# A change to a kernel

A Trainium2 kernel in raw Bass for eight cores. Each change is traced through the code before it is run; then its result is given, and at the end why.

## The inputs

From the reference program:

~~~python
kernel_name = 'mk_seq_postln_d1_jaxref_1024_c1c411'
~~~

The reference program's inputs, by name, type and shape, before any split over the cores:

~~~text
L0_attn_hidden_states: float32 [4, 4096, 1024]
L0_attn_Wq: float32 [256, 1024]
L0_attn_Wk: float32 [256, 1024]
L0_attn_Wv: float32 [1024, 1024]
L0_attn_Wo: float32 [1024, 1024]
L0_attn_gamma: float32 [16]
L0_attn_beta: float32 [16]
L0_ffn_Wp1: float32 [1024, 128]
L0_ffn_bp1: float32 [128]
L0_ffn_Wp2: float32 [128, 8]
L0_ffn_bp2: float32 [8]
L0_ffn_W1: float32 [8, 1024, 2048]
L0_ffn_b1: float32 [8, 2048]
L0_ffn_W2: float32 [8, 2048, 1024]
L0_ffn_b2: float32 [8, 1024]
L0_ffn_Wo: float32 [1024, 1024]
L0_ffn_bo: float32 [1024]
~~~

## The kernel

This version passes the check below. Parts that the changes do not touch are left out, as marked.

~~~python
import numpy as np
import concourse.bass as bass
import concourse.mybir as mybir
from concourse.bass_utils import run_bass_kernel_spmd
from contextlib import ExitStack
F32 = mybir.dt.float32
BF16 = mybir.dt.bfloat16
I32 = mybir.dt.int32
AF = mybir.ActivationFunctionType
ALU = mybir.AluOpType
AX = mybir.AxisListType
B, T, D = 4, 4096, 1024
H, FD, HD = 16, 16, 64
F = 2048
E = 8
NAV = 128
EPS_LN = 1e-5
EPS_Z = 1e-10
NO = 16
NX = 6
VW = 65
POS = [4 * ((c // 2) % 4) + 2 * (c // 8) + c % 2 for c in range(H)]
HEAD = [POS.index(p) for p in range(H)]
# ... lines 24 to 26 left out
T_ORDER = [("kq", 0), ("qfT", 0), ("qfT", 1), ("kq", 1), ("rt", 0)]
for _i in range(NO):
    T_ORDER += [("kq", _i + 2)] if _i + 2 < NO else []
    T_ORDER += [("oT", _i)]
    T_ORDER += [("qfT", 2 * _i + 2)] if _i + 1 < NO else []
    T_ORDER += [("rt", {1: 2, 2: 4, 3: 6}[_i])] if _i in (1, 2, 3) else []
    T_ORDER += [("qfT", 2 * _i + 3)] if _i + 1 < NO else []
    T_ORDER += [("rt", {0: 1, 1: 3, 2: 5}[_i])] if _i in (0, 1, 2) else []
    T_ORDER += [("x1T", _i - 12)] if _i >= 12 else []
T_AT = {u: n for n, u in enumerate(T_ORDER)}
NT = len(T_ORDER)
def p_o(i, half):
    return half if i == 0 else 3 * i + 1 + half
def p_wo(i):
    return 3 * i + 6 if i < NO - 1 else 49
def p_out(i):
    return 50 + i
def g_h(st, ft):
    return 28 * st + ft
def g_x1T(st, tc):
    return 28 * st + 16 + tc
def g_r(st, dt):
    return 28 * st + (20 if st < 3 else 16) + dt
SEMS = ("iota setup cst wo wo2_0 wo2_1 qf_last one wkc wqc qk_ps v_ps st_ps sq var std cr v kf pre pre8 stot "
        "sfree qf8 eo eoz xlb t_ps t s_ps s p_ps p qf mask var1 std1 rstd1 x1 wp rt1 rt2 rt3 rt4 rt5 idx bias "
        "w2 g_ps g bo xb var2 std2 y st0 st1 m0 wk0 wk1 wk2 wk3 wq0 wq1 wq2 wq3 wv0 wv1 wv2 wv3 "
        "x0 x1b x2 x3 x4 x5 xr0 xr1 xr2 w1").split()
def build_nc():
    nc = bass.Bass("TRN2", target_bir_lowering=False)
    d = {}
    for name, shape in [
        ("xo", [NO, 128, 1024]), ("xw", [NO, 128, 1024]), ("xres", [T // 2, D]), ("xl", [128, 8]),
        ("cmask", [1, 1]), ("wq", [128, 2048]), ("wk", [128, 2048]), ("wv", [128, 8192]), ("wo", [128, 8192]),
        ("gamma", [1, FD]), ("beta", [1, FD]),
        ("wp1", [128, 1024]), ("bp1", [128, 1]), ("wp2", [NAV, E]), ("bp2", [1, E]),
        ("W1", [E * 1024, F]), ("W2", [E * F, D]), ("b1", [E * 128, 16]), ("b2", [E * 128, 8]),
        ("wo2", [128, 8192]), ("bo", [1, D]),
    ]:
        d[name] = nc.dram_tensor(name, shape, F32, kind="ExternalInput").ap()
    out_h = nc.dram_tensor("out", [T // 2, D], F32, kind="ExternalOutput").ap()
    with ExitStack() as stack:
        en = stack.enter_context
        WP = en(nc.sbuf_tensor("wproj", [128, 18432], BF16))
        WO = en(nc.sbuf_tensor("wo_h", [128, 8192], BF16))
        VX = en(nc.sbuf_tensor("vx", [128, NO * 1040], BF16))
        XN = en(nc.sbuf_tensor("xn", [128, NO * 768], BF16))
        PRE = en(nc.sbuf_tensor("pre", [128, NO * 1300], BF16))
        FQ = en(nc.sbuf_tensor("feat", [128, 2 * 2176], BF16))
        QFT = en(nc.sbuf_tensor("qfT", [128, 2 * 2048], BF16))
        KQ = en(nc.sbuf_tensor("kq", [128, 2 * 896], BF16))
        ATT = en(nc.sbuf_tensor("att", [128, 2 * 2048], BF16))
        XR = en(nc.sbuf_tensor("xr", [128, 3 * 1024], F32))
        OSB = en(nc.sbuf_tensor("osb", [128, 2 * 1024], BF16))
        OT0 = en(nc.sbuf_tensor("oT", [128, 1024], BF16))
        X1T = en(nc.sbuf_tensor("x1T", [128, 4096], BF16))
        CF = en(nc.sbuf_tensor("cf", [128, C_N], F32))
        ident = en(nc.sbuf_tensor("ident", [128, 128], BF16))
        one = en(nc.sbuf_tensor("one", [128, 1], BF16))
        io = en(nc.sbuf_tensor("io", [128, 48], I32))
        tmp = en(nc.sbuf_tensor("tmp", [128, 64], F32))
        st = en(nc.sbuf_tensor("st", [128, 128], F32))
        rtf = en(nc.sbuf_tensor("rtf", [128, 256], F32))
        rtb = en(nc.sbuf_tensor("rtb", [128, 48], BF16))
        idx = en(nc.sbuf_tensor("idx", [128, 32], I32))
        p01 = en(nc.psum_tensor("p01", [128, 1024], F32))
        p23 = en(nc.psum_tensor("p23", [128, 1024], F32))
        p45 = en(nc.psum_tensor("p45", [128, 1024], F32))
        p67 = en(nc.psum_tensor("p67", [128, 1024], F32))
        s = {nm: en(nc.semaphore("s_" + nm)) for nm in SEMS}
        blk = en(nc.Block())
        wqk3 = WP[:, 0:4096].rearrange("p (k n) -> p k n", n=512)
        wv3 = WP[:, 4096:12288].rearrange("p (k n) -> p k n", n=1024)
        xt = [WP[:, 12288 + 1024 * i:12288 + 1024 * (i + 1)] for i in range(NX)]
        W1E = WP[:, 0:16384]
        HSB = WO
# ... lines 102 to 104 left out
        OT = [OT0[:], XN[:, 9728:10752]]
        xe = [XN[:, 10752 + 512 * i:10752 + 512 * (i + 1)] for i in range(2)]
        qx = [XN[:, 8960 + 384 * i:8960 + 384 * (i + 1)] for i in range(2)]
        pre = [PRE[:, 1300 * i:1300 * (i + 1)] for i in range(NO)]
        wstage = [PRE[:, 0:4096].bitcast(F32), PRE[:, 4096:8192].bitcast(F32)]
        W2E = PRE[:, 0:16384]
        WO2 = XN[:, 0:8192]
        RT = XN[:, 8192:12288]
        kf = [FQ[:, 2176 * i:2176 * (i + 1)] for i in range(2)]
        XB = FQ[:, 0:4096].bitcast(F32)
        soth = QFT[:, 0:2600].bitcast(F32)
        YO = QFT[:, 0:4096].bitcast(F32)
        sqb = ATT[:, 0:1024].bitcast(F32)
        crb = ATT[:, 1024:2048].bitcast(F32)
        cgb = ATT[:, 2048:2560]
        qfl = XR[0:1, 2048:3072].bitcast(BF16)
        WP1 = WP[:, 16384:18432].bitcast(F32)
        qfl8 = OSB[0:1, 0:128]
        xnl = OSB[0:1, 128:512]
        stf = X1T[:, 0:2600].bitcast(F32)
        STOT = X1T[:, 2600:3900]
        olast = OSB[0:1, 1024:2048]
        iod = X1T[:, 0:256].bitcast(I32)
        att = [ATT[:, 2048 * i:2048 * (i + 1)] for i in range(2)]
        BO = OSB[:, 0:2048].bitcast(F32)
        xr = [XR[:, 1024 * i:1024 * (i + 1)] for i in range(3)]
        kT = [KQ[:, 896 * i:896 * i + 256] for i in range(2)]
        qeo = [KQ[:, 896 * i + 256:896 * i + 768] for i in range(2)]
        qf8T = [KQ[:, 896 * i + 768:896 * i + 896] for i in range(2)]
        gam = CF[:, C_GB:C_GB + 16]
        bet = CF[:, C_GB + 16:C_GB + 32]
        mask8 = CF[:, C_M8:C_M8 + 260]
        onesf = CF[:, C_ONE:C_ONE + 128]
        qkb = [p23[:, 512:1024], p45[:, 0:512]]
        vb = [p45[:, 512:1024], p67[:, 0:512], p67[:, 512:1024]]
        sthi = p23[:, 0:390]
        pp = [p01, p23]
        sb = [p45[:, 0:512], p45[:, 512:1024]]
        tb = [p67[:, 0:512], p67[:, 512:1024]]
        gb = sb + tb
        xsem = [s[n] for n in ("x0", "x1b", "x2", "x3", "x4", "x5")]
        def stcol(pos):
            return p01[:, (pos // 7) * 512 + (pos % 7) * 65:][:, 0:65] if pos < 14 else sthi[:, (pos - 14) * 65:][:, 0:65]
        def window(a, off, dims):
            return bass.AP(a.tensor, a.offset + off, [[a.ap[0][0], a.ap[0][1]]] + dims)
        @blk.gpsimd
        def _(eng):
# ... lines 152 to 156 left out
            def load_x(ci):
                if ci >= NX:
                    eng.wait_ge(s["v_ps"], 2 * (ci - NX) + 2)
                src = d["xo"][ci] if ci < NO else d["xw"][ci - NO]
                eng.dma_start(xt[ci % NX], src).then_inc(xsem[ci % NX], 16)
            def own_rows(j):
                eng.wait_ge(s["pre"], j + 1)
                if j == 0:
                    eng.wait_ge(s["setup"], 1)
                eng.tensor_tensor(pre[j][:, 1040:1300], pre[j][:, 1040:1300], mask8, ALU.mult).then_inc(s["pre8"], 1)
            eng.memset(XN[:, 10752:11776], 0.0).then_inc(s["eoz"], 1)
            load_x(0)
# ... lines 169 to 179 left out
            def even_odd(i):
                x4 = xe[i % 2].rearrange("p (b a g f) -> p b a g f", a=2, g=8, f=16)
                q4 = xn[i][:, 0:256].rearrange("p (b g f) -> p b g f", g=8, f=16)
                if i >= 2:
                    eng.wait_ge(s["t_ps"], T_AT["kq", i - 2] + 1)
                if i == 0:
                    eng.wait_ge(s["kf"], 2 * NO)
                for a in range(2):
                    ins = eng.tensor_copy(x4[:, :, a, a::2, :], q4[:, :, a::2, :])
                ins.then_inc(s["eo"], 1)
            def masks(i, u0):
                for u in (u0, u0 + 1):
                    eng.wait_ge(s["s"], 4 * i + u + 1)
                    a4 = att[i % 2][:, 512 * u:512 * (u + 1)]
                    eng.affine_select(a4, a4, pattern=[[0, 4], [1, 128]], compare_op=ALU.is_ge, fill=0.0,
                                      base=0, channel_multiplier=-1).then_inc(s["mask"], 1)
            def load_w1(k):
                eng.indirect_dma_start(W1E[:, 2048 * k:2048 * (k + 1)], None, d["W1"],
                                       bass.IndirectOffsetOnAxis(ap=idx[:, k:k + 1], axis=0)).then_inc(s["w1"], 16)
            def load_w2(f):
                eng.wait_ge(s["p_ps"], p_o((2048 * (f + 1) - 1) // 2600, 1) + 1)
                eng.indirect_dma_start(W2E[:, 1024 * f:1024 * (f + 1)], None, d["W2"],
                                       bass.IndirectOffsetOnAxis(ap=idx[:, 8 + f:9 + f], axis=0)).then_inc(s["w2"], 16)
            eng.wait_ge(s["eoz"], 1)
            even_odd(0)
# ... lines 205 to 208 left out
            for i in range(NO):
# ... lines 210 to 214 left out
                if i == 4:
                    eng.wait_ge(s["idx"], 1)
                    eng.indirect_dma_start(CF[:, C_B1:C_B1 + 16], None, d["b1"],
                                           bass.IndirectOffsetOnAxis(ap=idx[:, 24:25], axis=0)).then_inc(s["bias"], 16)
                    eng.indirect_dma_start(CF[:, C_B2:C_B2 + 8], None, d["b2"],
                                           bass.IndirectOffsetOnAxis(ap=idx[:, 24:25], axis=0)).then_inc(s["bias"], 16)
                if 4 <= i < 8:
                    load_w1(2 * i - 8)
                    load_w1(2 * i - 7)
                if i in (9, 10, 11, 12):
                    for f in range(3 * (i - 9), 3 * (i - 9) + 3):
                        load_w2(f)
                if i == 13:
                    for f in range(12, 14):
                        load_w2(f)
                if i == 14:
                    for f in range(14, 16):
                        load_w2(f)
                    eng.wait_ge(s["t_ps"], T_AT["kq", 10] + 1)
                    eng.dma_start(WO2[:, 0:4096], d["wo2"][:, 0:4096]).then_inc(s["wo2_0"], 16)
                    eng.dma_start(WO2[:, 4096:8192], d["wo2"][:, 4096:8192]).then_inc(s["wo2_1"], 16)
            eng.wait_ge(s["bo"], 1)
            for i in range(NO):
                eng.wait_ge(s["x1"], i + 1)
                if i >= 2:
                    eng.wait_ge(s["var2"], i - 1)
                eng.tensor_tensor(XB[:, 1024 * (i % 2):1024 * (i % 2 + 1)], vx[i][:, 0:1024], BO,
                                  ALU.add).then_inc(s["xb"], 1)
        @blk.sync
        def _(eng):
            for j in range(4):
                eng.dma_start(wstage[0][:, 512 * j:512 * (j + 1)],
                              d["wk"][:, 512 * j:512 * (j + 1)]).then_inc(s["wk%d" % j], 16)
            for off, nm, n in ((C_GB, "gamma", 16), (C_GB + 16, "beta", 16), (C_M, "cmask", 1), (C_BP2, "bp2", 8)):
                eng.dma_start(CF[:, off:off + n], d[nm].broadcast_to([128, n])).then_inc(s["cst"], 16)
            for off, nm, n in ((C_XL, "xl", 8), (C_WP2, "wp2", 8), (C_BP1, "bp1", 1)):
                eng.dma_start(CF[:, off:off + n], d[nm]).then_inc(s["cst"], 16)
            for j in range(4):
                eng.dma_start(wstage[1][:, 512 * j:512 * (j + 1)],
                              d["wq"][:, 512 * j:512 * (j + 1)]).then_inc(s["wq%d" % j], 16)
            eng.wait_ge(s["v_ps"], 4 * NO)
            eng.dma_start(WP1, d["wp1"]).then_inc(s["wp"], 16)
            for i in range(NO):
                if i == 2:
                    eng.wait_ge(s["t_ps"], T_AT["rt", 0] + 1)
                if i >= 3:
                    eng.wait_ge(s["x1"], i - 2)
                eng.dma_start(xr[i % 3], d["xres"][128 * i:128 * (i + 1), :]).then_inc(s["xr%d" % (i % 3)], 16)
            eng.wait_ge(s["t_ps"], T_AT["oT", NO - 1] + 1)
            eng.dma_start(BO, d["bo"].broadcast_to([128, D])).then_inc(s["m0"], 16)
            for i in range(NO):
                eng.wait_ge(s["y"], i + 1)
                eng.dma_start(out_h[128 * i:128 * (i + 1), :],
                              YO[:, 1024 * (i % 2):1024 * (i % 2 + 1)]).then_inc(s["st%d" % (i % 2)], 16)
            eng.wait_ge(s["st0"], 8 * 16)
            eng.wait_ge(s["st1"], 8 * 16)
        @blk.tensor
        def _(eng):
            def project(ci):
                x = xt[ci % NX]
                eng.wait_ge(xsem[ci % NX], 16 * (ci // NX + 1))
                if ci == 0:
                    eng.wait_ge(s["wkc"], 4)
                if ci == NO:
                    eng.wait_ge(s["wqc"], 4)
                if ci >= 2:
                    eng.wait_ge(s["cr"], ci - 1)
                c0 = 256 if ci < NO else 0
                for k in range(8):
                    ins = eng.matmul(qkb[ci % 2][:, c0:512], x[:, 128 * k:128 * (k + 1)], wqk3[:, k, c0:512],
                                     start=(k == 0), stop=(k == 7))
# ... lines 286 to 325 left out
            def tuse(name, i):
                n = T_AT[name, i]
                if n >= 2:
                    eng.wait_ge(s["t"], n - 1)
                return tb[n % 2]
            def kq(i):
                t = tuse("kq", i).bitcast(BF16)
                eng.wait_ge(s["qf8"], i + 1)
                eng.wait_ge(s["eo"], i + 1)
                for b in range(2):
                    eng.transpose(t[:, 128 * b:128 * (b + 1)], xn[i][:, 256 + 128 * b:384 + 128 * b], ident[:])
                for b in range(4):
                    eng.transpose(t[:, 256 + 128 * b:384 + 128 * b], xe[i % 2][:, 128 * b:128 * (b + 1)], ident[:])
                eng.transpose(t[:, 768:896], kf[i % 2][:, 2048:2176], ident[:]).then_inc(s["t_ps"], 1)
            def qfT(i, half):
                t = tuse("qfT", 2 * i + half).bitcast(BF16)
                eng.wait_ge(s["qf"], i + 1)
                for p in range(8):
                    c = HEAD[8 * half + p]
                    ins = eng.transpose(t[:, 128 * p:128 * (p + 1)], kf[i % 2][:, 128 * c:128 * (c + 1)], ident[:])
                ins.then_inc(s["t_ps"], 1)
            def scores(i, u):
                n = 4 * i + u
                if u == 0:
                    eng.wait_ge(s["t"], T_AT["kq", i] + 1)
                if n >= 2:
                    eng.wait_ge(s["s"], n - 1)
                for b in range(2):
                    ins = eng.matmul(sb[n % 2][:, 256 * b:256 * (b + 1)], kT[i % 2][32 * u:32 * (u + 1), 128 * b:128 * (b + 1)],
                                     qeo[i % 2][32 * u:32 * (u + 1), 256 * b:256 * (b + 1)], start=True, stop=True,
                                     skip_group_check=True, tile_position=(32 * u, 0))
                ins.then_inc(s["s_ps"], 1)
            def output(i, half):
# ... lines 359 to 361 left out
                else:
                    eng.wait_ge(s["sfree"], 1)
                eng.wait_ge(s["t"], T_AT["qfT", 2 * i + half] + 1)
                if half == 0:
                    eng.wait_ge(s["pre8"], i + 1)
# ... lines 367 to 384 left out
                ins.then_inc(s["p_ps"], 1)
            def oT(i):
                t = tuse("oT", i).bitcast(BF16)
                eng.wait_ge(s["p"], p_o(i, 1) + 1)
                for k in range(8):
                    ins = eng.transpose(t[:, 128 * k:128 * (k + 1)], OSB[:, 1024 * (i % 2) + 128 * k:1024 * (i % 2) + 128 * (k + 1)],
                                        ident[:])
                ins.then_inc(s["t_ps"], 1)
            def wo(i, w):
                n = p_wo(i)
                if w == 0:
                    eng.wait_ge(s["p"], n - 1)
                    eng.wait_ge(s["t"], T_AT["oT", i] + 1)
                for k in range(8):
                    ins = eng.matmul(pp[n % 2][:, 512 * w:512 * (w + 1)], OT[i % 2][:, 128 * k:128 * (k + 1)],
                                     WO[:, 1024 * k + 512 * w:1024 * k + 512 * (w + 1)], start=(k == 0), stop=(k == 7))
                if w == 1:
                    ins.then_inc(s["p_ps"], 1)
            def x1T(t, i):
                eng.wait_ge(s["x1"], i + 1)
                for k in range(8):
                    ins = eng.transpose(t[:, 128 * k:128 * (k + 1)], vx[i][:, 128 * k:128 * (k + 1)], ident[:])
                return ins
            def router(n):
                if n == 0:
                    t = tuse("rt", 0)
                    eng.wait_ge(s["qf_last"], 1)
                    for c in range(17):
                        src = qfl[:, 128 * c:128 * (c + 1)] if c < 16 else qfl8
                        ins = eng.matmul(t[:, c:c + 1], src, one[0:1, 0:1], start=True, stop=True)
                    ins.then_inc(s["t_ps"], 1)
                    return
                t = tuse("rt", n)
                if n == 1:
                    eng.wait_ge(s["p"], 4)
                    for k in range(8):
                        ins = eng.matmul(t[:, k:k + 1], olast[:, 128 * k:128 * (k + 1)], one[0:1, 0:1], start=True, stop=True)
                elif n == 2:
                    eng.wait_ge(s["t"], T_AT["rt", 1] + 1)
                    for m in range(8):
                        for k in range(8):
                            ins = eng.matmul(t[:, m:m + 1], WO[:, 1024 * k + 128 * m:1024 * k + 128 * (m + 1)],
                                             rtb[:, 32 + k:33 + k], start=(k == 0), stop=(k == 7))
                elif n == 3:
                    eng.wait_ge(s["rt1"], 1)
                    ins = eng.matmul(t[:, 0:1], onesf, rtf[:, 16:17], start=True, stop=True)
                elif n == 4:
                    eng.wait_ge(s["rt2"], 1)
                    ins = eng.matmul(t[:, 0:1], onesf, rtf[:, 34:35], start=True, stop=True)
                elif n == 5:
                    eng.wait_ge(s["rt3"], 1)
                    for k in range(8):
                        ins = eng.matmul(t[:, 0:1], WP1[:, 128 * k:128 * (k + 1)], rtf[:, 40 + k:41 + k],
                                         start=(k == 0), stop=(k == 7))
                else:
                    eng.wait_ge(s["t"], T_AT["rt", 5] + 1)
                    ins = eng.matmul(t[:, 0:8], rtf[:, 64:192], CF[:, C_WP2:C_WP2 + 8], start=True, stop=True)
                ins.then_inc(s["t_ps"], 1)
            def router_out(half):
                if half == 0:
                    eng.wait_ge(s["stot"], 1)
                    eng.wait_ge(s["t"], T_AT["rt", 0] + 1)
                eng.wait_ge(s["p"], half + 1)
                bank = pp[half]
# ... lines 449 to 470 left out
            for i in range(NO):
# ... lines 472 to 496 left out
                if i >= 12:
                    x1T(tuse("x1T", i - 12).bitcast(BF16), i - 12).then_inc(s["t_ps"], 1)
            wo(NO - 1, 0)
            wo(NO - 1, 1)
            x1t3 = X1T[:].rearrange("p (k t) -> p k t", t=512)
            def guse(n):
                if n >= 4:
                    eng.wait_ge(s["g"], n - 3)
                return gb[n % 4]
# ... lines 506 to 508 left out
            for sc in range(4):
                if sc > 0:
                    eng.wait_ge(s["g"], g_x1T(sc - 1, 3) + 1)
                for ft in range(16):
                    g = guse(g_h(sc, ft))
                    for k in range(8):
                        ins = eng.matmul(g, W1E[:, 2048 * k + 128 * ft:2048 * k + 128 * (ft + 1)], x1t3[:, k, :],
                                         start=(k == 0), stop=(k == 7))
                    ins.then_inc(s["g_ps"], 1)
                if sc < 3:
                    for tc in range(4):
                        g = guse(g_x1T(sc, tc))
                        x1T(g.bitcast(BF16), 4 * sc + 4 + tc).then_inc(s["g_ps"], 1)
                if sc == 0:
                    eng.wait_ge(s["w2"], 16 * 16)
                for dt in range(8):
                    g = guse(g_r(sc, dt))
                    for f in range(16):
                        if dt == 0:
                            eng.wait_ge(s["g"], g_h(sc, f) + 1)
                        ins = eng.matmul(g, W2E[:, 1024 * f + 128 * dt:1024 * f + 128 * (dt + 1)], HSB[:, 512 * f:512 * (f + 1)],
                                         start=(f == 0), stop=(f == 15))
                    ins.then_inc(s["g_ps"], 1)
                for tc in range(4):
                    n = p_out(4 * sc + tc)
                    eng.wait_ge(s["p"], n - 1)
                    for w in range(2):
                        for k in range(8):
                            if sc == 0 and tc == 0 and w == 0 and k % 4 == 0:
                                eng.wait_ge(s["wo2_%d" % (k // 4)], 16)
                            if tc == 0 and w == 0:
                                eng.wait_ge(s["g"], g_r(sc, k) + 1)
                            ins = eng.matmul(pp[n % 2][:, 512 * w:512 * (w + 1)], RT[:, 512 * k + 128 * tc:512 * k + 128 * (tc + 1)],
                                             WO2[:, 1024 * k + 512 * w:1024 * k + 512 * (w + 1)], start=(k == 0), stop=(k == 7))
                    ins.then_inc(s["p_ps"], 1)
        @blk.scalar
        def _(eng):
            def project(ci):
# ... lines 547 to 560 left out
                eng.activation(tmp[:, c0 // 16:32], st[:, 32 + c0 // 16:64], AF.Sqrt, bias=CF[:, C_EPS:C_EPS + 1],
                               scale=1.0 / 16).then_inc(s["std"], 1)
            def prefix(j):
                eng.wait_ge(s["st_ps"], NO + j)
# ... lines 565 to 573 left out
                eng.activation(pre[j][:, 0:910].rearrange("p (a n) -> p a n", n=455), lo, AF.Identity, scale=sc)
                eng.activation(pre[j][:, 910:1300], sthi, AF.Identity, scale=sc).then_inc(s["pre"], 1)
            eng.wait_ge(s["setup"], 1)
            for ci in range(2 * NO):
# ... lines 578 to 584 left out
            eng.activation(tmp[0:1, 0:16], st[0:1, 32:48], AF.Sqrt, bias=CF[0:1, C_EPS:C_EPS + 1],
                           scale=1.0 / 16).then_inc(s["std"], 1)
            def tuse(name, i):
                n = T_AT[name, i]
                eng.wait_ge(s["t_ps"], n + 1)
                return tb[n % 2]
            def kq(i):
                t = tuse("kq", i).bitcast(BF16)
                if i >= 2:
                    eng.wait_ge(s["p_ps"], p_o(i - 2, 1) + 1)
                eng.copy(KQ[:, 896 * (i % 2):896 * (i % 2 + 1)], t[:, 0:896]).then_inc(s["t"], 1)
            def qfT(i, half):
                t = tuse("qfT", 2 * i + half).bitcast(BF16)
                if i == 0:
                    eng.wait_ge(s["sfree"], 1)
                if i >= 2:
                    eng.wait_ge(s["p_ps"], p_o(i - 2, half) + 1)
                eng.copy(QFT[:, 2048 * (i % 2) + 1024 * half:2048 * (i % 2) + 1024 * (half + 1)], t).then_inc(s["t"], 1)
            def scores(i, u):
                n = 4 * i + u
                eng.wait_ge(s["s_ps"], n + 1)
                if i >= 2:
                    eng.wait_ge(s["p_ps"], p_o(i - 2, u // 2) + 1)
                eng.activation(att[i % 2][:, 512 * u:512 * (u + 1)], sb[n % 2], AF.Square, scale=0.25).then_inc(s["s"], 1)
            def oT(i):
                t = tuse("oT", i).bitcast(BF16)
                if i >= 2:
                    eng.wait_ge(s["p_ps"], p_wo(i - 2) + 1)
                eng.copy(OT[i % 2], t).then_inc(s["t"], 1)
            def x1T(t, tc):
                return eng.copy(X1T[:].rearrange("p (k t) -> p k t", t=512)[:, :, 128 * tc:128 * (tc + 1)],
                                t.rearrange("p (k t) -> p k t", t=128))
            def std1(i):
                eng.wait_ge(s["var1"], i + 1)
                o = 8 * (i % 2)
                eng.activation(st[:, o + 2:o + 3], st[:, o + 1:o + 2], AF.Sqrt, bias=CF[:, C_EPS:C_EPS + 1],
                               scale=1.0).then_inc(s["std1"], 1)
            def norm1(i):
                o = 8 * (i % 2)
                eng.wait_ge(s["rstd1"], i + 1)
                eng.activation(vx[i][:, 0:1024], xr[i % 3], AF.Identity, bias=st[:, o + 4:o + 5],
                               scale=st[:, o + 3:o + 4]).then_inc(s["x1"], 1)
            def router(n):
                t = tuse("rt", n)
                if n == 0:
                    eng.copy(rtb[:, 8:25], t[:, 0:17]).then_inc(s["t"], 1)
                elif n == 1:
                    eng.copy(rtb[:, 32:40], t[:, 0:8]).then_inc(s["t"], 1)
                elif n == 2:
                    eng.copy(rtf[:, 0:8], t[:, 0:8]).then_inc(s["t"], 1)
                elif n == 3:
                    eng.activation(rtf[:, 17:18], t[:, 0:1], AF.Copy, bias=0.0, scale=1.0 / D).then_inc(s["t"], 1)
                elif n == 4:
                    eng.activation(rtf[:, 35:36], t[:, 0:1], AF.Sqrt, bias=CF[:, C_EPS:C_EPS + 1],
                                   scale=1.0 / D).then_inc(s["t"], 1)
                elif n == 5:
                    eng.activation(rtf[:, 64:192], t[:, 0:1].broadcast_to([128, 128]), AF.Gelu,
                                   bias=CF[:, C_BP1:C_BP1 + 1]).then_inc(s["t"], 1)
                else:
                    eng.copy(rtf[:, 200:208], t[:, 0:8]).then_inc(s["t"], 1)
# ... lines 645 to 653 left out
            for i in range(NO):
                if i + 2 < NO:
                    kq(i + 2)
                if i + 1 < NO:
                    scores(i + 1, 0)
                    scores(i + 1, 1)
                if i >= 3:
                    norm1(i - 3)
                oT(i)
                if i + 1 < NO:
                    qfT(i + 1, 0)
                    scores(i + 1, 2)
                    scores(i + 1, 3)
                if i >= 2:
                    std1(i - 2)
                if i in (1, 2, 3):
                    router(2 * i)
                if i + 1 < NO:
                    qfT(i + 1, 1)
                if i in (0, 1, 2):
                    router(2 * i + 1)
                if i >= 12:
                    x1T(tuse("x1T", i - 12).bitcast(BF16), i - 12).then_inc(s["t"], 1)
            norm1(NO - 3)
            std1(NO - 2)
            norm1(NO - 2)
            std1(NO - 1)
            norm1(NO - 1)
            def gwait(n):
                eng.wait_ge(s["g_ps"], n + 1)
                return gb[n % 4]
            eng.wait_ge(s["m0"], 16)
            eng.activation(BO, BO, AF.Copy, bias=0.0, scale=0.15).then_inc(s["bo"], 1)
            eng.wait_ge(s["bias"], 32)
            for sc in range(4):
                for ft in range(16):
                    g = gwait(g_h(sc, ft))
                    if sc == 0 and ft == 0:
                        eng.wait_ge(s["p_ps"], p_wo(NO - 1) + 1)
                    eng.activation(HSB[:, 512 * ft:512 * (ft + 1)], g, AF.Gelu,
                                   bias=CF[:, C_B1 + ft:C_B1 + ft + 1]).then_inc(s["g"], 1)
                if sc < 3:
                    for tc in range(4):
                        x1T(gwait(g_x1T(sc, tc)).bitcast(BF16), tc).then_inc(s["g"], 1)
                for dt in range(8):
                    g = gwait(g_r(sc, dt))
                    eng.activation(RT[:, 512 * dt:512 * (dt + 1)], g, AF.Identity,
                                   bias=CF[:, C_B2 + dt:C_B2 + dt + 1]).then_inc(s["g"], 1)
                for tc in range(4):
                    n = 4 * sc + tc
                    o = 8 * (n % 2)
                    eng.wait_ge(s["var2"], n + 1)
                    eng.activation(st[:, o + 2:o + 3], st[:, o + 1:o + 2], AF.Sqrt, bias=CF[:, C_EPS4:C_EPS4 + 1],
                                   scale=1.0).then_inc(s["std2"], 1)
        @blk.vector
        def _(eng):
            eng.wait_ge(s["iota"], 1)
            eng.tensor_scalar(ident[:], iod, 0, None, ALU.is_equal)
            eng.memset(one[:], 1.0)
            eng.memset(onesf, 1.0)
            eng.memset(CF[:, C_EPS:C_EPS + 1], EPS_LN)
            eng.memset(CF[:, C_EPS4:C_EPS4 + 1], EPS_LN / 4)
            eng.memset(VX[:].rearrange("p (h c) -> p h c", c=VW)[:, :, 64:65], 1.0).then_inc(s["one"], 1)
            eng.tensor_scalar(CF[:, C_SC:C_SC + 1], io[:, 0:1], 16, None, ALU.is_ge)
            eng.tensor_copy(CF[:, C_E8:C_E8 + 8], io[:, 40:48])
            eng.tensor_scalar(tmp[:, 0:16], io[:, 0:16], 0, None, ALU.is_ge)
            eng.tensor_scalar(tmp[:, 16:32], io[:, 0:16], 8, None, ALU.is_ge)
            eng.tensor_scalar(tmp[:, 32:48], io[:, 0:16], 16, None, ALU.is_ge)
            eng.drain()
            eng.tensor_tensor(tmp[:, 16:32], tmp[:, 0:16], tmp[:, 16:32], ALU.subtract)
            eng.tensor_tensor(tmp[:, 32:48], tmp[:, 0:16], tmp[:, 32:48], ALU.subtract)
            eng.drain()
            eng.reduce_sum(tmp[:, 48:52].unsqueeze(2), tmp[:, 16:32].rearrange("p (u j) -> p j u", j=4), axis=AX.X)
            eng.reduce_sum(CF[:, C_ME:C_ME + 1], tmp[:, 32:48].rearrange("p (u j) -> p j u", j=4)[:, 0, :], axis=AX.X)
            eng.tensor_scalar(CF[:, C_MO:C_MO + 1], CF[:, C_SC:C_SC + 1], -1.0, 2.0, ALU.mult, ALU.add)
            eng.tensor_scalar(CF[:, C_SC:C_SC + 1], CF[:, C_SC:C_SC + 1], 1.0 / 16, 1.0 / 16, ALU.mult, ALU.add)
            eng.drain()
            eng.tensor_scalar(tmp[:, 48:52], tmp[:, 48:52], CF[:, C_MO:C_MO + 1], None, ALU.mult)
            eng.drain()
            eng.tensor_copy(mask8.rearrange("p (j c) -> p j c", c=65), tmp[:, 48:52].unsqueeze(2).broadcast_to([128, 4, 65]))
            eng.tensor_scalar(CF[:, C_MO:C_MO + 1], CF[:, C_ME:C_ME + 1], -1.0, 1.0, ALU.mult, ALU.add)
            eng.drain().then_inc(s["setup"], 1)
            def center(src, c0, j, done):
                w3 = src[:, 512 * j:512 * (j + 1)].rearrange("p (g f) -> p g f", f=16)
                eng.reduce_sum(st[:, 96:128].unsqueeze(2), w3, axis=AX.X)
                eng.drain()
                eng.tensor_scalar(st[:, 64:96], st[:, 96:128], 1.0 / 16, None, ALU.mult)
                eng.drain()
                eng.tensor_tensor(wqk3[:, 2 * j:2 * j + 2, c0:c0 + 256].rearrange("p k (h f) -> p k h f", f=16),
                                  w3.rearrange("p (k h) f -> p k h f", k=2),
                                  st[:, 64:96].rearrange("p (k h) -> p k h", k=2).unsqueeze(3).broadcast_to([128, 2, 16, 16]),
                                  ALU.subtract).then_inc(done, 1)
            for j in range(4):
                eng.wait_ge(s["wk%d" % j], 16)
# ... lines 748 to 751 left out
            def var(ci, P, c0, c1):
                g0, g1 = c0 // 16, c1 // 16
                eng.wait_ge(s["sq"], ci + 1)
                if ci >= 1:
                    eng.wait_ge(s["std"], ci)
                eng.reduce_sum(st[0:P, 32 + g0:32 + g1].unsqueeze(2),
                               sqb[0:P, c0:c1].rearrange("p (g f) -> p g f", f=16), axis=AX.X).then_inc(s["var"], 1)
            def scale(ci, P, c0, c1):
                g0, g1 = c0 // 16, c1 // 16
                n = g1 - g0
# ... lines 762 to 764 left out
                eng.tensor_tensor(crb[0:P, c0:c1].rearrange("p (g f) -> p g f", f=16),
                                  qkb[ci % 2][0:P, c0:c1].rearrange("p (g f) -> p g f", f=16),
                                  tmp[0:P, 32 + g0:32 + g1].unsqueeze(2).broadcast_to([P, n, 16]),
                                  ALU.mult).then_inc(s["cr"], 1)
                eng.drain()
                eng.tensor_tensor(cgb[0:P, c0:c1].rearrange("p (g f) -> p g f", f=16),
# ... lines 771 to 773 left out
            def shift(dst, P, c0, c1):
                eng.tensor_tensor(dst, cgb[0:P, c0:c1].rearrange("p (g f) -> p g f", f=16),
                                  bet[0:P].unsqueeze(1).broadcast_to([P, 16, 16]), ALU.add)
            def wrap(x):
                x3 = x.rearrange("p (g f) -> p g f", f=24)
                eng.drain()
                eng.tensor_copy(x3[:, :, 16:24], x3[:, :, 0:8])
                eng.drain()
            def small_features(dst8, x):
                for b in range(2):
                    ins = eng.tensor_tensor(window(dst8, 16 * b, [[32, 4], [8, 2], [1, 8]]),
                                            window(x, 192 * b, [[48, 4], [24, 2], [1, 8]]),
                                            window(x, 192 * b + 8, [[48, 4], [24, 2], [1, 8]]), ALU.mult)
                return ins
            def main_features(dst, x):
                return eng.tensor_tensor(dst.rearrange("p (h d i) -> p h d i", d=8, i=16),
                                         window(x, 0, [[24, 16], [0, 8], [1, 16]]),
                                         window(x, 0, [[24, 16], [1, 8], [1, 16]]), ALU.mult)
            def key_features(ci):
                k3 = kx[ci % 2].rearrange("p (g f) -> p g f", f=24)[:, :, 0:16]
                shift(k3, 128, 256, 512)
                if ci >= NO:
                    shift(xn[ci - NO][:, 0:256].rearrange("p (g f) -> p g f", f=16), 128, 0, 256)
                wrap(kx[ci % 2])
                if ci >= NO:
                    eng.tensor_copy(xn[ci - NO][:, 256:512].rearrange("p (g f) -> p g f", f=16), k3)
                if ci >= 2:
                    eng.wait_ge(s["st_ps"], ci - 1)
                small_features(kf[ci % 2][:, 2048:2176], kx[ci % 2])
                main_features(kf[ci % 2][:, 0:2048], kx[ci % 2]).then_inc(s["kf"], 1)
# ... lines 804 to 813 left out
            def query_small(i):
                if i >= 2:
                    eng.wait_ge(s["t_ps"], T_AT["kq", i - 2] + 1)
                eng.tensor_copy(qx[i % 2].rearrange("p (g f) -> p g f", f=24)[:, :, 0:16],
                                xn[i][:, 0:256].rearrange("p (g f) -> p g f", f=16))
                wrap(qx[i % 2])
                small_features(kf[i % 2][:, 2048:2176], qx[i % 2]).then_inc(s["qf8"], 1)
            def query_features(i):
                if i >= 2:
                    eng.wait_ge(s["t_ps"], T_AT["qfT", 2 * (i - 2) + 1] + 1)
                main_features(kf[i % 2][:, 0:2048], qx[i % 2]).then_inc(s["qf"], 1)
            eng.wait_ge(s["st_ps"], 2 * NO - 1)
# ... lines 826 to 846 left out
            eng.drain()
            eng.tensor_tensor(STOT[:, 1040:1300], STOT[:, 1040:1300], mask8, ALU.mult).then_inc(s["stot"], 1)
            def divide(bank, P, dst, n):
                o4 = bank[0:P].rearrange("p (a n) -> p a n", n=512)[:, :, 0:260].rearrange("p a (j c) -> p a j c", c=65)
                z4 = tmp[0:P, 0:8].rearrange("p (a j) -> p a j", j=4).unsqueeze(3)
                r4 = tmp[0:P, 8:16].rearrange("p (a j) -> p a j", j=4).unsqueeze(3)
                eng.wait_ge(s["p_ps"], n + 1)
                eng.tensor_scalar(z4, o4[:, :, :, 64:65], EPS_Z, None, ALU.add)
                eng.drain()
                eng.reciprocal(r4, z4)
                eng.drain()
                eng.tensor_tensor(dst.rearrange("p (a j c) -> p a j c", j=4, c=64), o4[:, :, :, 0:64],
                                  r4.broadcast_to([P, 2, 4, 64]), ALU.mult).then_inc(s["p"], 1)
                eng.drain()
            def residual(i):
                n = p_wo(i)
                y = xr[i % 3]
                eng.wait_ge(s["p_ps"], n + 1)
                eng.wait_ge(s["xr%d" % (i % 3)], 16 * (i // 3 + 1))
                eng.tensor_tensor(y, y, pp[n % 2][:], ALU.add).then_inc(s["p"], 1)
            def var1(i):
                o = 8 * (i % 2)
                y = xr[i % 3]
                eng.bn_stats(st[:, 16:22], y[:, 0:512])
                eng.bn_stats(st[:, 22:28], y[:, 512:1024])
                eng.drain()
                if i >= 2:
                    eng.wait_ge(s["x1"], i - 1)
                eng.bn_aggr(st[:, o:o + 2], st[:, 16:28]).then_inc(s["var1"], 1)
            def rstd1(i):
                o = 8 * (i % 2)
                eng.wait_ge(s["std1"], i + 1)
                eng.reciprocal(st[:, o + 3:o + 4], st[:, o + 2:o + 3])
                eng.drain()
                eng.scalar_tensor_tensor(st[:, o + 4:o + 5], st[:, o:o + 1], -1.0, st[:, o + 3:o + 4],
                                         ALU.mult, ALU.mult).then_inc(s["rstd1"], 1)
            def router(n):
                if n == 2:
                    eng.wait_ge(s["t"], T_AT["rt", 2] + 1)
                    eng.tensor_tensor(rtf[:, 8:16], rtf[:, 0:8], CF[:, C_XL:C_XL + 8], ALU.add)
                    eng.drain()
                    eng.reduce_sum(rtf[:, 16:17], rtf[:, 8:16], axis=AX.X).then_inc(s["rt1"], 1)
                elif n == 3:
                    eng.wait_ge(s["t"], T_AT["rt", 3] + 1)
                    eng.tensor_scalar(rtf[:, 18:26], rtf[:, 8:16], rtf[:, 17:18], None, ALU.subtract)
                    eng.drain()
                    eng.tensor_tensor(rtf[:, 26:34], rtf[:, 18:26], rtf[:, 18:26], ALU.mult)
                    eng.drain()
                    eng.reduce_sum(rtf[:, 34:35], rtf[:, 26:34], axis=AX.X).then_inc(s["rt2"], 1)
                elif n == 4:
                    eng.wait_ge(s["t"], T_AT["rt", 4] + 1)
                    eng.wait_ge(s["wp"], 16)
                    eng.reciprocal(rtf[:, 36:37], rtf[:, 35:36])
                    eng.drain()
                    eng.tensor_scalar(rtf[:, 40:48], rtf[:, 18:26], rtf[:, 36:37], None, ALU.mult).then_inc(s["rt3"], 1)
                else:
                    eng.wait_ge(s["t"], T_AT["rt", 6] + 1)
                    eng.tensor_tensor(rtf[:, 208:216], rtf[:, 200:208], CF[:, C_BP2:C_BP2 + 8], ALU.add)
                    eng.drain()
                    eng.tensor_reduce(rtf[:, 216:217], rtf[:, 208:216], axis=AX.X, op=ALU.max)
                    eng.drain()
                    eng.tensor_scalar(rtf[:, 224:232], rtf[:, 208:216], rtf[:, 216:217], None, ALU.is_ge)
                    eng.drain()
                    eng.scalar_tensor_tensor(rtf[:, 232:240], rtf[:, 224:232], -8.0, CF[:, C_E8:C_E8 + 8], ALU.mult, ALU.add)
                    eng.drain()
                    eng.tensor_reduce(rtf[:, 217:218], rtf[:, 232:240], axis=AX.X, op=ALU.min)
                    eng.drain()
                    eng.tensor_scalar(rtf[:, 218:219], rtf[:, 217:218], 1024.0, None, ALU.mult)
                    eng.tensor_scalar(rtf[:, 219:220], rtf[:, 217:218], 2048.0, None, ALU.mult)
                    eng.tensor_scalar(rtf[:, 220:221], rtf[:, 217:218], 128.0, None, ALU.mult)
                    eng.drain()
                    eng.tensor_scalar(idx[:, 0:8], io[:, 16:24], rtf[:, 218:219], None, ALU.add)
                    eng.tensor_scalar(idx[:, 8:24], io[:, 24:40], rtf[:, 219:220], None, ALU.add)
                    eng.tensor_scalar(idx[:, 24:25], io[:, 0:1], rtf[:, 220:221], None, ALU.add)
                    eng.drain().then_inc(s["idx"], 1)
            for i in range(NO):
                if i >= 3:
                    rstd1(i - 3)
                if i >= 2:
                    residual(i - 2)
                for half in range(2):
                    divide(pp[p_o(i, half) % 2], 128, OSB[:, 1024 * (i % 2) + 512 * half:1024 * (i % 2) + 512 * (half + 1)],
                           p_o(i, half))
                if i == 0:
                    divide(pp[0], 1, olast[:, 0:512], 2)
                    divide(pp[1], 1, olast[:, 512:1024], 3)
                if i + 2 < NO:
                    query_features(i + 2)
                if i == 2:
                    router(3)
                if i >= 2:
                    var1(i - 2)
                if i in (1, 2, 3):
                    router(2 * i)
                if i + 3 < NO:
                    query_small(i + 3)
            rstd1(NO - 3)
            for i in (NO - 2, NO - 1):
                residual(i)
                eng.drain()
                var1(i)
                rstd1(i)
            for i in range(NO):
                o = 8 * (i % 2)
                y = xr[i % 3]
                n = p_out(i)
                if i == 0:
                    eng.wait_ge(s["x1"], NO)
                eng.wait_ge(s["p_ps"], n + 1)
                eng.wait_ge(s["xb"], i + 1)
                eng.scalar_tensor_tensor(y, pp[n % 2][:], 0.15, XB[:, 1024 * (i % 2):1024 * (i % 2 + 1)],
                                         ALU.mult, ALU.add).then_inc(s["p"], 1)
                eng.drain()
                eng.bn_stats(st[:, 16:22], y[:, 0:512])
                eng.bn_stats(st[:, 22:28], y[:, 512:1024])
                eng.drain()
                eng.bn_aggr(st[:, o:o + 2], st[:, 16:28]).then_inc(s["var2"], 1)
                eng.wait_ge(s["std2"], i + 1)
                eng.reciprocal(st[:, o + 3:o + 4], st[:, o + 2:o + 3])
                eng.drain()
                if i >= 2:
                    eng.wait_ge(s["st%d" % (i % 2)], 16 * (i // 2))
                eng.tensor_scalar(YO[:, 1024 * (i % 2):1024 * (i % 2 + 1)], y, st[:, o:o + 1], st[:, o + 3:o + 4],
                                  ALU.subtract, ALU.mult).then_inc(s["y"], 1)
    return nc
_NC_CACHE = []
def kernel(**inputs):
    X = np.asarray(inputs["L0_attn_hidden_states"], dtype=np.float32)
    Wq = np.asarray(inputs["L0_attn_Wq"], dtype=np.float32)
    Wk = np.asarray(inputs["L0_attn_Wk"], dtype=np.float32)
    Wv = np.asarray(inputs["L0_attn_Wv"], dtype=np.float32)
    Wo = np.asarray(inputs["L0_attn_Wo"], dtype=np.float32)
    gamma = np.asarray(inputs["L0_attn_gamma"], dtype=np.float32)
    beta = np.asarray(inputs["L0_attn_beta"], dtype=np.float32)
    Wp1 = np.asarray(inputs["L0_ffn_Wp1"], dtype=np.float32)
    bp1 = np.asarray(inputs["L0_ffn_bp1"], dtype=np.float32)
    Wp2 = np.asarray(inputs["L0_ffn_Wp2"], dtype=np.float32)
    bp2 = np.asarray(inputs["L0_ffn_bp2"], dtype=np.float32)
    W1 = np.asarray(inputs["L0_ffn_W1"], dtype=np.float32)
    b1 = np.asarray(inputs["L0_ffn_b1"], dtype=np.float32)
    W2 = np.asarray(inputs["L0_ffn_W2"], dtype=np.float32)
    b2 = np.asarray(inputs["L0_ffn_b2"], dtype=np.float32)
    Wo2 = np.asarray(inputs["L0_ffn_Wo"], dtype=np.float32)
    bo = np.asarray(inputs["L0_ffn_bo"], dtype=np.float32)
    def rows(w):
        return np.ascontiguousarray(w.reshape(8, 128, -1).transpose(1, 0, 2).reshape(128, -1))
    wv = Wv.reshape(H, HD, D)[HEAD].reshape(H * HD, D)
    wo = Wo.T.reshape(H, HD, D)[HEAD].reshape(H * HD, D)
    shared = dict(
        wq=rows(Wq.T), wk=rows(Wk.T), wv=rows(wv.T), wo=rows(wo),
        gamma=gamma.reshape(1, FD), beta=beta.reshape(1, FD),
        wp1=rows(Wp1), bp1=bp1.reshape(NAV, 1), wp2=Wp2, bp2=bp2.reshape(1, E),
        W1=np.ascontiguousarray(W1.reshape(E, 8, 128, F).transpose(0, 2, 1, 3).reshape(E * 1024, F)),
        W2=np.ascontiguousarray(W2.reshape(E, 16, 128, D).transpose(0, 2, 1, 3).reshape(E * F, D)),
        b1=np.ascontiguousarray(b1.reshape(E, 16, 128).transpose(0, 2, 1).reshape(E * 128, 16)),
        b2=np.ascontiguousarray(b2.reshape(E, 8, 128).transpose(0, 2, 1).reshape(E * 128, 8)),
        wo2=rows(Wo2), bo=bo.reshape(1, D),
    )
    def chunks(x):
        return np.ascontiguousarray(x.reshape(NO, 128, 8, 128).transpose(0, 3, 2, 1).reshape(NO, 128, 1024))
    in_maps = []
    for c in range(8):
        b, hf = c // 2, c % 2
        own = X[b, hf * (T // 2):(hf + 1) * (T // 2)]
        other = X[b, (1 - hf) * (T // 2):(2 - hf) * (T // 2)]
        m = dict(shared)
        m["xo"] = chunks(other)
        m["xw"] = chunks(own)
        m["xres"] = np.ascontiguousarray(own)
        m["xl"] = np.ascontiguousarray(X[b, T - 1].reshape(8, 128).T)
        m["cmask"] = np.full((1, 1), hf, dtype=np.float32)
        in_maps.append(m)
    if not _NC_CACHE:
        _NC_CACHE.append(build_nc())
    nc = _NC_CACHE[0]
    res = run_bass_kernel_spmd(nc, in_maps, core_ids=list(range(8)))
    outp = np.empty((B, T, D), dtype=np.float32)
    for c in range(8):
        b, hf = c // 2, c % 2
        outp[b, hf * (T // 2):(hf + 1) * (T // 2)] = res.results[c]["out"]
    return outp
~~~

## The check

Each version is built for the chip and then run in the instruction-level simulator with its race detector on. The run must end, and the outputs must be finite and agree with the reference within bounds. A version can fail by a data race, a semaphore race, a deadlock, NaN or inf, wrong values, a read of memory that it has not written, or a refusal by the build. The simulator fills memory that was never written with NaN and refuses most reads of bytes that still belong to an earlier tile. The race detector takes semaphore waits and drains, with what follows from them, as order. Queue order serves between TensorE's matmuls and transposes, except in the row-tile case below; on another engine it does not order a compute instruction's write after an earlier compute instruction's read, whatever the distance. It also counts as data races, when nothing orders them, two engines on one PSUM bank and 32-partition quadrant, reads included; two matmuls from different row tiles of one tiling mode into one bank and quadrant; and two Pool instructions in which different Q7 cores both read or both write the same 16 partitions, the cores being counted from each operand's start partition. A wait on an engine's compute instruction covers its earlier compute instructions. Most reads of SBUF or PSUM bytes last written under another tensor's name are refused, padding included.

## Change 1, to the kernel above

~~~diff
--- before.py
+++ after.py
@@ -49,7 +49,7 @@
     return 28 * st + (20 if st < 3 else 16) + dt
 SEMS = ("iota setup cst wo wo2_0 wo2_1 qf_last one wkc wqc qk_ps v_ps st_ps sq var std cr v kf pre pre8 stot "
         "sfree qf8 eo eoz xlb t_ps t s_ps s p_ps p qf mask var1 std1 rstd1 x1 wp rt1 rt2 rt3 rt4 rt5 idx bias "
-        "w2 g_ps g bo xb var2 std2 y st0 st1 m0 wk0 wk1 wk2 wk3 wq0 wq1 wq2 wq3 wv0 wv1 wv2 wv3 "
+        "w2 g_ps g bo xb var2 std2 rstd2 y st0 st1 m0 wk0 wk1 wk2 wk3 wq0 wq1 wq2 wq3 wv0 wv1 wv2 wv3 "
         "x0 x1b x2 x3 x4 x5 xr0 xr1 xr2 w1").split()
 def build_nc():
     nc = bass.Bass("TRN2", target_bir_lowering=False)
@@ -126,7 +126,7 @@
         olast = OSB[0:1, 1024:2048]
         iod = X1T[:, 0:256].bitcast(I32)
         att = [ATT[:, 2048 * i:2048 * (i + 1)] for i in range(2)]
-        BO = OSB[:, 0:2048].bitcast(F32)
+        BO = WP[:, 16384:18432].bitcast(F32)
         xr = [XR[:, 1024 * i:1024 * (i + 1)] for i in range(3)]
         kT = [KQ[:, 896 * i:896 * i + 256] for i in range(2)]
         qeo = [KQ[:, 896 * i + 256:896 * i + 768] for i in range(2)]
@@ -257,11 +257,12 @@
             for i in range(NO):
                 if i == 2:
                     eng.wait_ge(s["t_ps"], T_AT["rt", 0] + 1)
+                if i == 6:
+                    eng.wait_ge(s["t_ps"], T_AT["rt", 5] + 1)
+                    eng.dma_start(BO, d["bo"].broadcast_to([128, D])).then_inc(s["m0"], 16)
                 if i >= 3:
                     eng.wait_ge(s["x1"], i - 2)
                 eng.dma_start(xr[i % 3], d["xres"][128 * i:128 * (i + 1), :]).then_inc(s["xr%d" % (i % 3)], 16)
-            eng.wait_ge(s["t_ps"], T_AT["oT", NO - 1] + 1)
-            eng.dma_start(BO, d["bo"].broadcast_to([128, D])).then_inc(s["m0"], 16)
             for i in range(NO):
                 eng.wait_ge(s["y"], i + 1)
                 eng.dma_start(out_h[128 * i:128 * (i + 1), :],
@@ -675,15 +676,9 @@
                 if i >= 12:
                     x1T(tuse("x1T", i - 12).bitcast(BF16), i - 12).then_inc(s["t"], 1)
             norm1(NO - 3)
-            std1(NO - 2)
-            norm1(NO - 2)
-            std1(NO - 1)
-            norm1(NO - 1)
             def gwait(n):
                 eng.wait_ge(s["g_ps"], n + 1)
                 return gb[n % 4]
-            eng.wait_ge(s["m0"], 16)
-            eng.activation(BO, BO, AF.Copy, bias=0.0, scale=0.15).then_inc(s["bo"], 1)
             eng.wait_ge(s["bias"], 32)
             for sc in range(4):
                 for ft in range(16):
@@ -692,6 +687,11 @@
                         eng.wait_ge(s["p_ps"], p_wo(NO - 1) + 1)
                     eng.activation(HSB[:, 512 * ft:512 * (ft + 1)], g, AF.Gelu,
                                    bias=CF[:, C_B1 + ft:C_B1 + ft + 1]).then_inc(s["g"], 1)
+                    if sc == 0 and ft == 3:
+                        std1(NO - 2)
+                        std1(NO - 1)
+                        norm1(NO - 2)
+                        norm1(NO - 1)
                 if sc < 3:
                     for tc in range(4):
                         x1T(gwait(g_x1T(sc, tc)).bitcast(BF16), tc).then_inc(s["g"], 1)
@@ -699,12 +699,16 @@
                     g = gwait(g_r(sc, dt))
                     eng.activation(RT[:, 512 * dt:512 * (dt + 1)], g, AF.Identity,
                                    bias=CF[:, C_B2 + dt:C_B2 + dt + 1]).then_inc(s["g"], 1)
-                for tc in range(4):
-                    n = 4 * sc + tc
+                for n in range(4 * sc - 1 if sc > 0 else 0, 4 * sc + 3 if sc < 3 else NO):
                     o = 8 * (n % 2)
                     eng.wait_ge(s["var2"], n + 1)
                     eng.activation(st[:, o + 2:o + 3], st[:, o + 1:o + 2], AF.Sqrt, bias=CF[:, C_EPS4:C_EPS4 + 1],
                                    scale=1.0).then_inc(s["std2"], 1)
+                    if n >= 2:
+                        eng.wait_ge(s["st%d" % (n % 2)], 16 * (n // 2))
+                    eng.wait_ge(s["rstd2"], n + 1)
+                    eng.activation(YO[:, 1024 * (n % 2):1024 * (n % 2 + 1)], xr[n % 3], AF.Identity,
+                                   bias=st[:, o + 4:o + 5], scale=st[:, o + 3:o + 4]).then_inc(s["y"], 1)
         @blk.vector
         def _(eng):
             eng.wait_ge(s["iota"], 1)
@@ -920,8 +924,6 @@
                     eng.tensor_scalar(idx[:, 24:25], io[:, 0:1], rtf[:, 220:221], None, ALU.add)
                     eng.drain().then_inc(s["idx"], 1)
             for i in range(NO):
-                if i >= 3:
-                    rstd1(i - 3)
                 if i >= 2:
                     residual(i - 2)
                 for half in range(2):
@@ -930,8 +932,13 @@
                 if i == 0:
                     divide(pp[0], 1, olast[:, 0:512], 2)
                     divide(pp[1], 1, olast[:, 512:1024], 3)
+                if i >= 3:
+                    rstd1(i - 3)
                 if i + 2 < NO:
                     query_features(i + 2)
+                if i == 10:
+                    eng.wait_ge(s["m0"], 16)
+                    eng.tensor_scalar(BO, BO, 0.15, None, ALU.mult).then_inc(s["bo"], 1)
                 if i == 2:
                     router(3)
                 if i >= 2:
@@ -945,13 +952,25 @@
                 residual(i)
                 eng.drain()
                 var1(i)
-                rstd1(i)
+            rstd1(NO - 2)
+            rstd1(NO - 1)
+            def rstd2(n):
+                o = 8 * (n % 2)
+                eng.wait_ge(s["std2"], n + 1)
+                eng.reciprocal(st[:, o + 3:o + 4], st[:, o + 2:o + 3])
+                eng.drain()
+                eng.scalar_tensor_tensor(st[:, o + 4:o + 5], st[:, o:o + 1], -1.0, st[:, o + 3:o + 4],
+                                         ALU.mult, ALU.mult).then_inc(s["rstd2"], 1)
             for i in range(NO):
                 o = 8 * (i % 2)
                 y = xr[i % 3]
                 n = p_out(i)
                 if i == 0:
                     eng.wait_ge(s["x1"], NO)
+                elif i % 4 == 0:
+                    rstd2(i - 1)
+                if i >= 3:
+                    eng.wait_ge(s["y"], i - 2)
                 eng.wait_ge(s["p_ps"], n + 1)
                 eng.wait_ge(s["xb"], i + 1)
                 eng.scalar_tensor_tensor(y, pp[n % 2][:], 0.15, XB[:, 1024 * (i % 2):1024 * (i % 2 + 1)],
@@ -960,14 +979,11 @@
                 eng.bn_stats(st[:, 16:22], y[:, 0:512])
                 eng.bn_stats(st[:, 22:28], y[:, 512:1024])
                 eng.drain()
+                if i >= 2:
+                    eng.wait_ge(s["y"], i - 1)
                 eng.bn_aggr(st[:, o:o + 2], st[:, 16:28]).then_inc(s["var2"], 1)
-                eng.wait_ge(s["std2"], i + 1)
-                eng.reciprocal(st[:, o + 3:o + 4], st[:, o + 2:o + 3])
-                eng.drain()
-                if i >= 2:
-                    eng.wait_ge(s["st%d" % (i % 2)], 16 * (i // 2))
-                eng.tensor_scalar(YO[:, 1024 * (i % 2):1024 * (i % 2 + 1)], y, st[:, o:o + 1], st[:, o + 3:o + 4],
-                                  ALU.subtract, ALU.mult).then_inc(s["y"], 1)
+                if i % 4 < 3 or i == NO - 1:
+                    rstd2(i)
     return nc
 _NC_CACHE = []
 def kernel(**inputs):
~~~

### Trace

1. Hunks in order.
- `SEMS` gains `rstd2`.
- `BO` moves from `OSB[:, 0:2048]` to `WP[:, 16384:18432]`, the bytes of `WP1`.
- Sync issues the `bo` DMA at i == 6 behind `t_ps`, where it used to follow the last `oT`.
- Scalar: `std1/norm1` for 14 and 15 move inside the sc 0 loop after ft == 3. The `m0` wait and the BO scaling leave this engine.
- Scalar: the closing loop takes n = 0..2, 3..6, 7..10, 11..15 and writes `YO`, incrementing `y`.
- Vector: `rstd1(i - 3)` moves behind the divides. BO scaling with `bo` goes to i == 10. The tail runs both `var1` before both `rstd1`. `rstd2` is new, with `y` waits, and the YO write is removed.

2. Who last used the new BO bytes? `xt[4]` and `xt[5]` lie there, but sync waits `v_ps` 4*NO before loading `WP1`. The only reads of `WP1` are in PE `router(5)`, and the DMA waits `T_AT["rt", 5] + 1`. That matmul waited `rt3`, which the vector engine raises after `wp` reached 16, so the write after write is ordered too. `W1E` ends at 16384 and does not touch BO. The tensor name stays `wproj`. Closed.

3. Can the vector wait on `m0` at i == 10 hang? Sync reaches i == 6 after the i = 5 load, which needs x1 >= 3, given by `norm1(2)` in scalar trip 5. rt 5 is at trip 2 of `T_ORDER`. Neither needs vector trip 10. The scaling is fp32 in place over identical addresses, and Pool reads BO after `bo`. Closed.

4. Does the moved `rstd1(i - 3)` form a cycle? Scalar trip i first does `kq(i + 2)`, which waits `p_o(i, 1) + 1`, so output(i) has finished before `norm1(i - 3)` waits on it, up to i = 13. At i = 14 and 15 the att and qfT operands were made one trip earlier by scalar, and scores(i + 1, 0..1) are consumed before `norm1`. `oT(i)` waits for the divides, which do not need `norm1(i - 3)`. No cycle appears in the printed waits.
 For `st`: reciprocal(i - 3) overwrites o+3 that `norm1(i - 5)` read. `var1(i - 3)` had waited x1 >= i - 4, which is that read. Closed.

5. Vector tail. `var1(14)` waits x1 >= 13, i.e. `norm1(12)` at scalar trip 15. `var1(15)` waits x1 >= 14, i.e. `norm1(13)`, which scalar runs right after its loop, with `rstd1(13)` issued before the tail. Then scalar takes four HSB tiles. PE has issued `wo(15)` before the FFN and needs no x1 of 14 or 15 for them. `std1(14)` and `std1(15)` need var1 = 15 and 16, both given before `rstd1(14)`. The `eng.drain()` after `residual(15)` separates `bn_aggr(14)` from the next `bn_stats`. No hang and no hazard.

6. Final loop, buffers. i = 0: x1 >= 16 covers the reads of xr and the st slots. i = 3: y >= 1 covers the scalar read of `xr[0]`; y >= 2 covers slot 1 from n = 1. i = 15: y >= 13 covers n = 12 and y >= 14 covers n = 13. `st[:, 16:28]`: after `bn_aggr(i)` either `rstd2(i)` follows at once, or, at i = 3, 7, 11, `rstd2(i - 1)` opens the next trip. Both wait `std2`, which scalar raised after `var2`. Scalar reads xr, o+3 and o+4 behind `rstd2`, whose wait covers earlier vector instructions. For YO, n = 2 waits st0 >= 16 and n = 15 waits st1 >= 112; both match one DMA per trip.

7. Final loop, progress. At i = 4 the vector waits `std2` 4, given by scalar in sc 1 at n = 3, after RT of sc 1. That needs PE sc 1 hidden and RT groups, not vector i = 4. PE out 54 waits p >= 53, satisfied through i = 2. `xb` 5 waits var2 >= 3. Closed.

8. What did the old `bo` order besides BO? Pool runs `eng.wait_ge(s["bo"], 1)` and then writes `XB`, which is `FQ[:, 0:4096]`, the bytes of `kf`. Before, `bo` came from scalar after `norm1(NO - 1)`, hence after `wo(15)` and every PE transpose of `kf`. Now `bo` rises at vector trip 10, while kf is still needed: `query_features(15)` writes `kf[1]` at vector trip 13 and PE `qfT(15, 0/1)` transposes it afterwards.

9. Which waits remain on Pool before XB(0) and XB(1)? `x1` 1 and 2, from scalar trips 3 and 4; no `var2` wait for i < 2; the w2 waits end at p_o(12, 1); the wo2 wait is kq 10. The strongest other wait is in `masks(15, 2)`, `s` >= 64, from scalar scores(15, 3), provided its call, in left-out lines, precedes the tail. That would cover `kf[0]`, whose last readers belong to chunk 14, and `qfT(15, 0)`, which scalar copied before scores(15, 2). So XB(0) closes under that reading.

10. XB(1) writes FQ 2048..4095. `kf[1]` starts at 2176, so it covers kf[1] columns 0..1919. `qfT(15, 1)` reads heads with POS >= 8: c = 4..7 and 12..15, columns 512..1023 and 1536..2047. The first range is entirely inside XB(1).
 Scalar copies `qfT(i + 1, 1)` after scores(i + 1, 3), so s = 64 says nothing about that copy. Does it cover the PE transposes? Only if PE issues `qfT(15, 1)` before scores(15, 3). The PE loop is left out; `T_ORDER` fixes the transpose order but not the scores' place in it. If PE follows scalar's order, with scores 2 and 3 between the qfT halves, no wait orders Pool's write after the PE read. Pool and PE are unsynchronized apart from semaphores; the Trainium skill's architecture page says engines run in parallel and synchronize only through them.

11. Does some other chain help? `t_ps` for qfT 31 is awaited by scalar only, and the `x1` values Pool waits for are far older. `bo` itself carries only vector history up to trip 10. Nothing printed closes it.

12. Weighing: the buffer rotations, counts and deadlock candidates close. What stays open is the loss of the late `bo` as a fence for the XB alias. The likely forecast is a data race between Pool's XB(1) write and PE's `qfT(15, 1)` read of `kf[1]`; a pass remains possible if the unprinted PE loop puts that transpose ahead of the last scores.

Verdict before the run: it fails with a data race (chance of passing: 32 in 100).

### Result

The version failed with a data race.

~~~text
RaceCondition: Single-core race (core 0)
WRITE(feat) without proper synchronization with prior op READ(feat) which is PE instruction #2925, but this WRITE is only synchronized with PE instructions through #2916.
Prior Instruction I-4072 :  PE Matmult out=[dt.bfloat16@p67_set+1024:[[2048, 128], [1, 128]]] in=[dt.bfloat16@ident_set:[[128, 128], [1, 128]], dt.bfloat16@feat_set+2688:[[4352, 128], [1, 128]]] start_tensor_calc=True stop_tensor_calc=True is_transpose=True tile_size=(128, 128) tile_position=(0, 0) 
Current Instruction I-400 :  PL TensorTensor out=[dt.float32@feat_set+1024:[[2176, 128], [1, 1024]]] in=[dt.bfloat16@vx_set+1040:[[16640, 128], [1, 1024]], dt.float32@wproj_set+8192:[[9216, 128], [1, 1024]]] op=AluOpType.add  update:S[s_xb]++1
~~~

## Trying a fix

Step 10 found it: Pool's I-400 writes `XB(1)` at `feat` fp32 +1024, while PE #2925, `qfT(15, 1)`, reads bf16 +2688, head 4 of `kf[1]`; Pool is ordered only through PE #2916. Pool must wait for that transpose; delaying `bo` would undo the early scaling.

~~~diff
--- before.py
+++ after.py
@@ -235,4 +235,5 @@
                     eng.dma_start(WO2[:, 4096:8192], d["wo2"][:, 4096:8192]).then_inc(s["wo2_1"], 16)
             eng.wait_ge(s["bo"], 1)
+            eng.wait_ge(s["t_ps"], T_AT["qfT", 2 * NO - 1] + 1)
             for i in range(NO):
                 eng.wait_ge(s["x1"], i + 1)
~~~

`t_ps` at `T_AT["qfT", 31] + 1` covers the last transpose of `kf[1]` and the earlier PE reads of both buffers, so both first `XB` writes follow them. That transpose needs vector trip 13 and earlier scalar copies, but no `xb`, so no cycle arises. Each `t_ps` increment comes from PE in order, so the count is exact. The remaining risk is a second fault in the reordered tail that this race hid. Chance of passing: 90 in 100.

The patched version passed the check.

The pass confirms that PE's last `kf` transpose was the missing order, and that no cycle or second fault shows; the patched version was not run on a chip. The try's argument that no cycle arises rests partly on the left-out lines of the Pool and PE loops; the pass, not the print, settles it. The wait cures the fault. It also holds `XB(0)` for a half that only `XB(1)` overlaps; an `if i == 1:` in Pool's last loop was another place. "delaying `bo` would undo the early scaling" is too strong: a later instruction could raise `bo` alone.

## Why change 1 failed

The Trainium skill's architecture page gives the rule: engines run in parallel and synchronize only through semaphores. Before the change, scalar raised `bo` after `norm1(NO - 1)`, hence after `wo(15)` and every transpose of `kf`, so that one wait guarded the alias as well as `BO`. On a chip the overwrite could corrupt query features if Pool arrives first; not run, and timing may hide it.

The trace in hindsight. Steps 8 to 10 decided it: the lost `bo` fence, the `FQ` alias and the exact columns (512 to 1023, inside 0 to 1919 of `kf[1]`). Their numbers hold when recounted.

Step 9 rested on the left-out place of the `masks` calls, and step 10 left the PE order open ("The PE loop is left out"). The message settles the pair: the read comes after the last PE instruction that Pool is ordered behind. That `s` at 64 is what orders Pool that far is likely, not printed. No race was reported on `XB(0)`, as step 9 expected. The patched version alone would not show this, since its added wait stands before `XB(0)` too.

To carry over. When a semaphore increment is moved earlier or to another engine, list every buffer its waiter reads or writes afterwards, aliases included, and check that the remaining waits still cover the last conflicting accesses on each engine: earlier writes before a read, earlier reads and writes before a write.
